# Decoder block: masked self-attention, context attention, gated feed-forward in fp32

A Trainium2 kernel in raw Bass, and a series of changes to it. Each change is traced through the code, then its result is given.

The kernel runs one decoder block over four batches as a static schedule: every engine walks the same steps from `FIRST` to `END`, eight slots a step, and `plan` gives each projection job a slot and a PSUM bank. The tensor engine computes scores, transposes, value products and projections, and builds fp32-grade products from high and low F32R halves in `three`. The vector and scalar engines empty the banks, take maxima and exponentials and apply the layer norms, while gpsimd scales probabilities, splits weights and adds residuals. The sync queue loads and stores through buffers that are reused over time, such as `xres`, `V[1]` and the bytes of `cx`, which later hold `res2`, `f_xln` and `res1`. Only counting semaphores order the engines against each other, so each queue's program order and each awaited count carry the correctness.

## The inputs

The reference program's inputs, by name, type and shape:

~~~text
x: float32 [4, 512, 512]
ctx_2048: float32 [4, 512, 512]
L0_attn_q_w: float32 [512, 512]
L0_attn_q_b: float32 [512]
L0_attn_k_w: float32 [512, 512]
L0_attn_k_b: float32 [512]
L0_attn_v_w: float32 [512, 512]
L0_attn_v_b: float32 [512]
L0_attn_o_w: float32 [512, 512]
L0_attn_o_b: float32 [512]
L0_ffn_W_up: float32 [512, 512]
L0_ffn_W_down: float32 [512, 512]
L0_ffn_W_gate: float32 [8, 512]
L0_ffn_W_expert: float32 [512, 512]
~~~

## The kernel

This version passes the check below. Parts that the changes do not touch are left out, as marked.

~~~python
from contextlib import ExitStack
import concourse.bass as bass
from concourse import mybir
ALU = mybir.AluOpType
ACT = mybir.ActivationFunctionType
F32 = mybir.dt.float32
F32R = mybir.dt.float32r
BF16 = mybir.dt.bfloat16
B, T, D, NH = 4, 512, 512, 16
HD = D // NH
PART = 128
NT = T // PART
KC = D // PART
PAIRS = NH // 2
NE = 8
SCALE = HD ** -0.5
EPS = 1e-5
MASKED = -1.0e38
BIG = 3.0e38
RS = 3 * HD
OFF = [PART * q * (q + 1) // 2 for q in range(NT + 1)]
T_ACT, T_DVE = (0, 1, 4, 5), (2, 3, 6, 7)
QL, QH, KH, KL = range(4)
def f32(ap):
    return ap.bitcast(F32)
def wait_alone(eng, sem, value, passed):
    eng.wait_ge(sem, value)
    eng.sem_inc(passed, 1)
def need(eng, sem, value):
    if value > 0:
        eng.wait_ge(sem, value)
NPS, NGS = B * PAIRS, B * KC
NP, NG = 2 * NPS, 2 * NGS
FIRST = -4
ORDER = "s" * 14 + "cscscc" + "c" * 12
IS_SELF = [k == "s" for k in ORDER]
RANK = [ORDER[:G].count(ORDER[G]) for G in range(NG)]
SELF_AT = [G for G in range(NG) if IS_SELF[G]]
CROSS_AT = [G for G in range(NG) if not IS_SELF[G]]
SELF_END = 2 * SELF_AT[-1] + 3
WQ, WK, WV, WO = range(4)
UP, EXPERT, DOWN, HID = WV, WQ, WK, WO
GSTEPS = NT + 5
GATE_AT, UP_AT, TURN_AT, EXP_AT, DOWN_AT, UNITS = 8, 12, 13, 28, 44, 60
RING = 6
L_PV = {KC * b - 3: b for b in range(1, B)}
NS, NTB = 3, 2
FEED = tuple(PAIRS * (PAIRS * (f + B + 1) + 2) + 4 for f in range(B))
def own(G):
    return 0 <= G < NG and IS_SELF[G]
def other(G):
    return 0 <= G < NG and not IS_SELF[G]
def own_rank(P):
    return 2 * RANK[P // 2] + P % 2
def feed_start(f):
    return FEED[f]
def stats_slots(j):
    z = PAIRS * PAIRS * (j - 1)
    if j <= B:
        z -= 2 * PAIRS if j == B else 0
        return [z - 8, z - 7, z, z + 1]
    if j == B + 2:
        return [z + 14, z + 15, z + 20, z + 21]
    return [z + 1, z + 5, z + 9, z + 13] if j == B + 1 else [z - 7, z - 3, z + 1, z + 5]
def norm_slots(j):
    z = PAIRS * PAIRS * (j - 1)
    if j < B:
        return [z + 16, z + 17, z + 24, z + 25]
    if j == B:
        return [z + 2, z + 3, z + 5, z + 6]
    return [z + 28, z + 29, z + 32, z + 33]
def f_stats_slots(f):
    z = PAIRS * (PAIRS * (f + B + 1) + 1)
    return [z + 1, z + 2, z + 4, z + 5]
def f_norm_slots(f):
    z = PAIRS * (PAIRS * (f + B + 1) + 2)
    return [z, z + 1, z + 2, z + 3]
END = (feed_start(B - 1) + UNITS) // PAIRS + 1
def plan():
    jobs = []
    def put(key, step, slot, slots, held=0):
        jobs.append((PAIRS * step + slot, slots, held, key))
    for n, G in enumerate(SELF_AT):
        put(("Q", n), 2 * G - 4, 4 if n and n % KC == 0 else 0, 4)
        put(("K", n), 2 * G - 3, 0, 4)
    for b in range(B):
        for t in range(NT):
            if b:
                put(("V", b, t), PAIRS * b - 3 + t, 4, 4)
                if t:
                    put(("L", b, t), PAIRS * b - 5, 4 + t + t // 3, 1)
            else:
                put(("V", b, t), t - 2, 4, 4)
            if b == B - 1:
                put(("O", b, t), SELF_END + min(t, 2), 4 * (t // 3), 4)
            elif b == B - 2:
                put(("O", b, t), (25, 28, 29, 29)[t], 4 * (t // 3), 4)
            else:
                put(("O", b, t), PAIRS * (b + 1) + 1 + t, 4 if t < 2 else 0, 4)
    for f in range(B):
        u = feed_start(f)
        put(("FG", f), 0, u + GATE_AT, 4, 3)
        for m in range(KC):
            put(("FL", f, m), 0, u + 1 + 2 * m, 1)
            put(("FU", f, m), 0, u + UP_AT + 4 * m, 4)
            put(("FE", f, m), 0, u + EXP_AT + 4 * m, 4)
            put(("FD", f, m), 0, u + DOWN_AT + 4 * m, 4)
    jobs.sort(key=lambda job: job[0])
    last, free = [None] * 2, [-10 ** 6] * 2
    bank_of, before, running, ended = {}, {}, {}, {}
    for z, slots, held, key in jobs:
        n = free.index(min(free))
        assert free[n] <= z
        bank_of[key], before[key] = n, last[n]
        last[n], free[n] = key, z + slots + held
        for part in range(slots):
            running.setdefault(z + part, []).append((key, part))
        ended.setdefault(z + slots, []).append(key)
    for b in range(1, B):
        z, key = PAIRS * (PAIRS * b - 5) + 4, ("L", b, 0)
        bank_of[key] = 2
        running.setdefault(z, []).append((key, 0))
        ended.setdefault(z + 1, []).append(key)
    spans = [sorted((z, z + slots + held, key) for z, slots, held, key in jobs if bank_of[key] == n) for n in range(2)]
    users = {n: [(z, end, key) for z, end, key in spans[n]] for n in range(2)}
    latest = {("t", n): None for n in range(NTB)}
    stamp = {("t", n): -10 ** 6 + n for n in range(NTB)}
    turn_bank, turn_before = {}, {}
    for P in range(NP):
        for i in range(PAIRS):
            z = PAIRS * P + i
            choice = [("t", n) for n in range(NTB)]
            for n in range(2):
                if z > PAIRS and all(end + 2 <= z or start >= z + 4 for start, end, key in users[n] if key[0] != "T"):
                    choice.append(("m", n))
            at = {c: max([start for start, end, key in users[c[1]] if start < z], default=-10 ** 6) if c[0] == "m" else stamp[c]
                  for c in choice}
# ... lines 138 to 153 left out
BANK_OF, BEFORE, RUNNING, ENDED, TURN_BANK, TURN_BEFORE = plan()
def decoder_block(nc, dram):
# ... lines 156 to 158 left out
    with ExitStack() as ctx:
        def sb(name, shape, dt=F32):
            return ctx.enter_context(nc.sbuf_tensor(name, shape, dt))
        def sem(name):
            return ctx.enter_context(nc.semaphore(name))
        def bank(name):
            return ctx.enter_context(nc.psum_tensor(name, [PART, T], F32))
# ... lines 166 to 168 left out
        xT_hi = sb("xT_hi", [PART, KC, T], F32R)
        xT_lo = sb("xT_lo", [PART, KC, T], F32R)
        stage = sb("stage", [PART, 2, 4, T], F32R)
        stack = sb("stack", [PART, 2, 2, 2, T], F32R)
        V = [sb("V0", [PART, NT, D]), sb("V1", [PART, NT, D])]
        xln = V[0]
        probs = sb("probs", [PART, 3, OFF[NT]])
        prob = [sb(f"prob{kb}", [PART, 4, T - PART * kb]) for kb in range(NT)]
        xt = sb("xt", [PART, NT, D])
        xres = sb("xres", [PART, NT, D])
        kraw = sb("kraw", [PART, 2, T])
        cv = sb("cv", [PART, 2, NT, PART])
        cn = sb("cn", [PART, T])
        row = sb("row", [PART, T])
        o_bias, lg = row, row
        ident = sb("ident", [PART, PART])
        mask = sb("mask", [PART, T])
        neg_half = sb("neg_half", [PART, NT])
        bias = sb("bias", [PART, 3, KC])
        g_raw = sb("g_raw", [PART, KC, NE])
        g_hi = sb("g_hi", [PART, KC, PART], F32R)
        g_lo = sb("g_lo", [PART, KC, PART], F32R)
# ... lines 191 to 206 left out
        with nc.sbuf_tensor("cx", [PART, RING, 2, T], F32R) as cx:
            pass
        res2, f_xln, res1 = sb("res2", [PART, NT, D]), sb("f_xln", [PART, NT, D]), sb("res1", [PART, NT, D])
        RES = [xt, res1, res2, xres]
        raw = [probs.rearrange("p h n -> p (h n)")[:, 0:KC * D].rearrange("p (c n) -> p c n", c=KC),
               prob[0], xres, V[1]]
        f_raw = {UP: f_xln, EXPERT: V[1], DOWN: V[1]}
        s_bank = [bank(f"s{i}") for i in range(NS)]
        t_bank = [bank(f"t{i}") for i in range(NTB)]
        pv_bank = bank("pv")
        m_bank = [bank("m0"), bank("m1")]
        first_bank = [*m_bank, pv_bank, t_bank[0]]
        x_loaded = [sem(f"x_loaded{t}") for t in range(NT)]
        w_loaded = [[sem(f"w_loaded{i}{c}") for c in range(KC)] for i in range(4)]
# ... lines 221 to 251 left out
        def copied(P, i):
            if i in T_ACT:
                return t_act, len(T_ACT) * P + T_ACT.index(i) + 1
            return t_dve, len(T_DVE) * P + T_DVE.index(i) + 1
        def emptied(key):
            kind, n, m = key if len(key) == 3 else (*key, 0)
            if kind == "T":
                return copied(n, m)
            return {"L": (lnt_lo, KC * n + m + 1), "Q": (q_lo, SELF_AT[n] + 1 if kind == "Q" else 0), "K": (k_lo, n + 1), "V": (v_out, NT * n + m + 1),
                    "O": (o_out, NT * n + m + 1), "FL": (fl_lo, KC * n + m + 1),
                    "FG": (gate_out, n + 1), "FU": (h_lo_done, KC * n + m + 1), "FE": (exp_out, NT * n + m + 1),
                    "FD": (y_done, NT * n + m + 1)}[kind]
        def score_tile(P, i):
            return s_bank[(PAIRS * P + i) % NS][:, 0:PART * (i % NT + 1)]
        def turned_tile(P, i):
            kind, n = TURN_BANK[P, i]
            return (t_bank if kind == "t" else m_bank)[n][:, 0:T - PART * (i % NT)]
        def out_bank(key):
            return [*m_bank, pv_bank][BANK_OF[key]]
        def chunk(c):
            return slice(PART * c, PART * c + PART)
        @block.sync
        def _(sp):
            def load_x(dst, src):
                for t in range(NT):
                    sp.dma_start(dst[:, t, :], src[:, t, :]).then_inc(x_loaded[t], 16)
            def load_stack(P):
                G = P // 2
                sp.wait_ge(q_lo, G + 1)
                sp.wait_ge(k_lo if IS_SELF[G] else ck_lo, RANK[G] + 1)
                for h in range(2):
                    need(sp, s_mm, PAIRS * (P - 2) + NT * (h + 1))
                    j = 2 * (P % 2) + h
                    src = stage[HD * j:HD * j + HD, G % 2]
                    for r, pick in enumerate((slice(QH, KH + 1), slice(QH, KL + 1, 2), slice(QL, KH + 1, 2))):
                        sp.dma_start(f32(stack[HD * r:HD * r + HD, P % 2, h, :, :]), f32(src[:, pick, :]))\
                            .then_inc(stack_in[P % 2][h], 16)
            def load_kraw(G):
                n = RANK[G]
                need(sp, ck_lo, n - 1)
                sp.dma_start(kraw[:, n % 2, :], ctx_k[n // KC, :, n % KC, :]).then_inc(kraw_in[n % 2], 16)
            def load_values(G):
                n = RANK[G]
                if n >= 2:
                    sp.wait_ge(pv_done, NT * (CROSS_AT[n - 2] + 1))
                sp.dma_start(cv[:, n % 2, :, :], ctx_v[n // KC][:, :, chunk(n % KC)]).then_inc(v_loaded[n % 2], 16)
            def load_weight(name, slot):
                sp.dma_start(f_raw[slot][:, :, :], dram[name].rearrange("(c p) n -> p c n", p=PART))\
                    .then_inc(f_loaded[slot], 16)
            load_x(xt, x_in[0])
            for i in (WQ, WK):
# ... lines 303 to 311 left out
            for s in range(FIRST, END):
                if 0 <= s + 2 < NP:
                    load_stack(s + 2)
                b, p = divmod(s, PAIRS)
                if p == 4 and b + 2 < B:
                    sp.wait_ge(lnt_mm, KC * (b + 2))
                    load_x(xt, x_in[b + 2])
                if s == 1:
                    sp.wait_ge(w_lo_done[WV], KC)
                    sp.dma_start(xres[:, :, :], x_in[0]).then_inc(res_loaded, 16)
                if p == 5 + b // 3 and 1 <= b < B:
                    sp.wait_ge(o_out, NT * b)
                    sp.dma_start(x2[b - 1], xres[:, :, :]).then_inc(x2_stored[b - 1], 16)
                if p == 6 + b // 3 and 1 <= b < B:
                    sp.wait_ge(x2_stored[b - 1], 16)
                    sp.dma_start(xres[:, :, :], x_in[b]).then_inc(res_loaded, 16)
                if s == 20:
                    sp.wait_ge(lnt_mm, KC * B)
                    load_x(xt, x2[0])
                if s == 30:
                    sp.wait_ge(o_mm, NT * 3)
                    sp.wait_ge(x2_stored[1], 16)
                    load_x(res1, x2[1])
                if s % 2 == 0 and other(s // 2 + 3):
                    load_kraw(s // 2 + 3)
                if s % 2 == 1 and other((s + 1) // 2):
                    load_values((s + 1) // 2)
                if s == SELF_END:
                    sp.wait_ge(pv_done, NT * (SELF_AT[-1] + 1))
                    load_weight("expert", EXPERT)
                if s == SELF_END + 3:
                    sp.wait_ge(o_mm, NT * B)
                    load_weight("upT", UP)
                    sp.wait_ge(x2_stored[2], 16)
                    load_x(res2, x2[2])
                if s == SELF_END + 3:
                    sp.wait_ge(f_lo_done, KC)
                    load_weight("downT", DOWN)
                for f in range(B - 1):
                    if s == (feed_start(f) + UNITS) // PAIRS + 1:
                        sp.wait_ge(y_done, NT * (f + 1))
                        sp.dma_start(out[f], RES[f][:, :, :]).then_inc(y_stored, 16)
            for t in range(NT):
                sp.wait_ge(y_done, NT * (B - 1) + t + 1)
                sp.dma_start(out[B - 1][:, t, :], RES[B - 1][:, t, :]).then_inc(y_stored, 16)
            sp.wait_ge(y_stored, 16 * (B - 1 + NT))
        @block.tensor
        def _(pe):
            def scores(P, i):
                h, qb = divmod(i, NT)
                if qb == 0:
                    pe.wait_ge(stack_in[P % 2][h], 48 * (P // 2 + 1))
                need(pe, s_max, PAIRS * P + i - NS + 1)
                N = PART * (qb + 1)
                nc.tensor.matmul(score_tile(P, i), stack[0:RS, P % 2, h, 0, chunk(qb)],
                                 stack[0:RS, P % 2, h, 1, 0:N], start=True, stop=True).then_inc(s_mm, 1)
            def turn(P, i):
                h, kb = divmod(i, NT)
                if kb == 0:
                    if own(P // 2):
                        pe.wait_ge(p_done, PAIRS * own_rank(P) + NT * (h + 1))
                    else:
                        pe.wait_ge(p_exp, PAIRS * P + NT * (h + 1))
                if TURN_BEFORE[P, i] is not None:
                    pe.wait_ge(*emptied(TURN_BEFORE[P, i]))
                dst = turned_tile(P, i)
                for qb in range(kb, NT):
                    mm = nc.tensor.transpose(dst[:, chunk(qb - kb)],
                                             probs[:, (2 * P + h) % 3, OFF[qb] + PART * kb:OFF[qb] + PART * kb + PART],
                                             ident[:, :])
                mm.then_inc(t_mm, 1)
            def left(G):
                if IS_SELF[G]:
                    pe.wait_ge(cx_lo_done, RANK[G] + 1)
                else:
                    pe.wait_ge(c_mul, RANK[G] + 1)
            def values(G, kb):
                n = RANK[G]
                if kb == 0:
                    if G == 0:
                        pe.wait_ge(lnt_lo, KC)
                    if G in L_PV:
                        pe.wait_ge(lnt_lo, KC * L_PV[G] + 1)
                    if G > 0:
                        left(G - 1)
                    if other(G + 2):
                        pe.wait_ge(q_lo, G + 3)
                    if not IS_SELF[G]:
                        pe.wait_ge(v_loaded[n % 2], 16 * (n // 2 + 1))
                if IS_SELF[G]:
                    pe.wait_ge(v_out, NT * (n // KC) + kb + 1)
                    v = V[n // KC % 2][:, kb, chunk(n % KC)]
                else:
                    v = cv[:, n % 2, kb, :]
                pe.wait_ge(*copied(2 * G + 1, NT + kb))
                for j in range(4):
                    mm = nc.tensor.matmul(pv_bank[HD * j:HD * j + HD, PART * kb:T], v[:, HD * j:HD * j + HD],
                                          prob[kb][:, j, :], start=(kb == 0), stop=(kb == NT - 1))
                mm.then_inc(pv_done, 1)
            def three(dst, lhs, rhs, c):
                nc.tensor.matmul(dst, lhs[1], rhs[0], start=(c == 0), stop=False)
                nc.tensor.matmul(dst, lhs[0], rhs[1], start=False, stop=False)
                return nc.tensor.matmul(dst, lhs[0], rhs[0], start=False, stop=(c == KC - 1))
            def bank_for(key):
                if BANK_OF[key] == 2:
                    left(KC * key[1] - 4)
                elif BEFORE[key] is not None:
                    pe.wait_ge(*emptied(BEFORE[key]))
                else:
                    pe.wait_ge(lnt_lo, BANK_OF[key] + 1)
            def turn_x(dst, src, c):
                for t in range(NT):
                    mm = nc.tensor.transpose(dst[:, chunk(t)], src[:, t, chunk(c)], ident[:, :])
                return mm
            def fill(key, c):
# ... lines 427 to 431 left out
                if kind == "L":
                    if m == 0:
                        pe.wait_ge(ln_done, NT * (n + 1))
                    turn_x(dst, xt, m).then_inc(lnt_mm, 1)
                elif kind in ("Q", "K"):
                    w = WQ if kind == "Q" else WK
# ... lines 438 to 445 left out
                    if c == KC - 1:
                        mm.then_inc(q_mm if kind == "Q" else k_mm, 1)
                elif kind == "V":
                    if n == 0 and m == 0:
                        pe.wait_ge(w_lo_done[WV], c + 1)
                    mm = three(dst, (xT_hi[:, c, chunk(m)], xT_lo[:, c, chunk(m)]), (w_hi[:, WV, c, :], w_lo[:, WV, c, :]), c)
                    if c == KC - 1:
                        mm.then_inc(v_mm, 1)
                elif kind == "O":
                    if n == 0 and m == 0:
# ... lines 456 to 460 left out
                    if c == KC - 1:
                        mm.then_inc(o_mm, 1)
                elif kind == "FL":
                    if m == 0:
                        pe.wait_ge(f_ln, NT * (n + 1))
                    turn_x(dst, f_xln, m).then_inc(fl_mm, 1)
                elif kind == "FG":
                    pe.wait_ge(fl_lo, KC * n + c + 1)
                    if n == 0 and c == 0:
                        pe.wait_ge(g_lo_done, 1)
                    mm = three(dst, (g_hi[:, c, :], g_lo[:, c, :]), (xT_hi[:, c, :], xT_lo[:, c, :]), c)
                    if c == KC - 1:
                        mm.then_inc(gate_mm, 1)
                elif kind == "FU":
                    if n == 0 and m == 0:
                        pe.wait_ge(f_lo_done, KC + c + 1)
                    mm = three(dst, (w_hi[:, UP, c, chunk(m)], w_lo[:, UP, c, chunk(m)]), (xT_hi[:, c, :], xT_lo[:, c, :]), c)
                    if c == KC - 1:
                        mm.then_inc(up_mm, 1)
                elif kind == "FE":
                    if n == 0 and m == 0:
                        pe.wait_ge(f_lo_done, c + 1)
                    mm = three(dst, (xT_hi[:, c, chunk(m)], xT_lo[:, c, chunk(m)]),
                               (w_hi[:, EXPERT, c, :], w_lo[:, EXPERT, c, :]), c)
                    if c == KC - 1:
                        mm.then_inc(exp_mm, 1)
                elif kind == "FD":
                    if n == 0 and m == 0:
                        pe.wait_ge(f_lo_done, 2 * KC + c + 1)
                    if m == 0:
                        pe.wait_ge(h_lo_done, KC * n + c + 1)
                    mm = three(dst, (h_hi[:, c, chunk(m)], h_lo[:, c, chunk(m)]), (w_hi[:, DOWN, c, :], w_lo[:, DOWN, c, :]), c)
                    if c == KC - 1:
                        mm.then_inc(down_mm, 1)
            def queries(G):
                n = RANK[G]
                left(G - 3)
                if n % KC == 0:
                    pe.wait_ge(ln_done, NT * (B + n // KC + 1))
                turn_x(pv_bank, xln, n % KC).then_inc(q_mm, 1)
            def back(G):
                pe.wait_ge(cn_done, RANK[G] + 1)
                for t in range(NT):
                    mm = nc.tensor.transpose(pv_bank[:, chunk(t)], cn[:, chunk(t)], ident[:, :])
                mm.then_inc(c_mm, 1)
            def turn_gate(f):
                pe.wait_ge(lg_done, f + 1)
                dst = out_bank(("FG", f))
                for t in range(NT):
                    mm = nc.tensor.transpose(dst[:, chunk(t)], lg[:, chunk(t)], ident[:, :])
                mm.then_inc(gate_t, 1)
            pe.wait_ge(made, 5)
            for t in range(NT):
                pe.wait_ge(ln_done, t + 1)
                for c in range(KC):
                    mm = nc.tensor.transpose(first_bank[c][:, chunk(t)], xt[:, t, chunk(c)], ident[:, :])
                    if t == NT - 1:
                        mm.then_inc(lnt_mm, 1)
            for s in range(FIRST, END):
                for i in range(PAIRS):
                    z = PAIRS * s + i
                    if 0 <= s + 1 < NP:
                        scores(s + 1, i)
                    for key, part in RUNNING.get(z, ()):
                        fill(key, part)
                    if s % 2 == 0 and 0 <= s // 2 - 1 < NG and i == 0:
                        for kb in range(NT):
                            values(s // 2 - 1, kb)
                    if 0 <= s < NP:
                        turn(s, i)
                    for f in range(B):
                        if z == feed_start(f) + TURN_AT:
                            turn_gate(f)
                    if s % 2 == 1 and other((s + 3) // 2) and i == 1:
                        queries((s + 3) // 2)
                    if s % 2 == 0 and other(s // 2 - 1) and i == 4:
                        back(s // 2 - 1)
        @block.vector
        def _(dve):
            def top_of(P, i):
                h, qb = divmod(i, NT)
                N = PART * (qb + 1)
                dve.wait_ge(s_mm, PAIRS * P + i + 1)
                nc.vector.tensor_tensor_reduce(probs[:, (2 * P + h) % 3, OFF[qb]:OFF[qb + 1]], score_tile(P, i),
                                               mask[:, T - N:T], -SCALE, BIG, ALU.add, ALU.min,
                                               negmax[:, P % 2, h, qb:qb + 1]).then_inc(s_max, 1)
            def turned(P, i):
                h, kb = divmod(i, NT)
                dve.wait_ge(t_mm, PAIRS * P + i + 1)
                if P % 2 == 0:
                    need(dve, pv_done, NT * (P // 2 - 1) + kb + 1)
                nc.vector.tensor_copy(prob[kb][:, 2 * (P % 2) + h, :], turned_tile(P, i)).then_inc(t_dve, 1)
            def recip(P, h):
                dve.wait_ge(p_exp, PAIRS * P + NT * (h + 1))
                nc.vector.reciprocal(rsum[:, P % 2, h, :], rowsum[:, P % 2, h, :]).then_inc(r_done, 1)
            def c_recip(G):
                dve.wait_ge(p_exp, PAIRS * 2 * (G + 1))
                nc.vector.reciprocal(c_rsum[:, G % 2, :, :], c_rowsum[:, G % 3, :, :]).then_inc(cr_done, 1)
            def ln_stats(j, t):
                if j == 2 * B - 1:
                    dve.wait_ge(o_out, NT * B)
                else:
                    dve.wait_ge(x_loaded[t], 16 * (j + 1))
                src = xt if j < B else RES[j - B]
                nc.vector.bn_stats(stats[:, t, :], src[:, t, :]).then_inc(ln_stat, 1)
                dve.wait_ge(ln_stat, NT * j + t + 1)
                nc.vector.bn_aggr(mv[:, t, :], stats[:, t, :]).then_inc(ln_mv, 1)
            def f_stats_of(f, t):
                if t == 0:
                    dve.wait_ge(c_out, KC * (f + 1))
                nc.vector.bn_stats(f_stats[:, t, :], RES[f][:, t, :]).then_inc(f_stat, 1)
                dve.wait_ge(f_stat, NT * f + t + 1)
                nc.vector.bn_aggr(f_mv[:, t, :], f_stats[:, t, :]).then_inc(f_mv_done, 1)
            def split_lo(i, c):
                dve.wait_ge(w_hi_done[i], c + 1)
                nc.vector.tensor_tensor(w_lo[:, i, c, :], raw[i][:, c, :], f32(w_hi[:, i, c, :]), ALU.subtract)\
                    .then_inc(w_lo_done[i], 1)
            def ln_norm(j, t):
                if t == 0:
                    dve.wait_ge(ln_rstd, j + 1)
                    if j == B:
                        dve.wait_ge(pv_done, NT * KC * (B - 1))
                    if j > B:
                        dve.wait_ge(q_mm, CROSS_AT[KC * (j - B) - 1] + 1)
                src = xt if j < B else RES[j - B]
                dst = xt if j < B else xln
                nc.vector.tensor_scalar(dst[:, t, :], src[:, t, :], mv[:, t, 0:1], rstd[:, t:t + 1], ALU.subtract, ALU.mult)\
                    .then_inc(ln_done, 1)
            def f_norm(f, t):
                if t == 0:
                    dve.wait_ge(f_rstd_done, f + 1)
                    if f == 0:
                        dve.wait_ge(f_lo_done, 2 * KC)
                nc.vector.tensor_scalar(f_xln[:, t, :], RES[f][:, t, :], f_mv[:, t, 0:1], f_rstd[:, t:t + 1],
                                        ALU.subtract, ALU.mult).then_inc(f_ln, 1)
            def first_lo(c):
                dve.wait_ge(lnt_hi, c + 1)
                nc.vector.tensor_tensor(xT_lo[:, c, :], first_bank[c][:, :], f32(xT_hi[:, c, :]), ALU.subtract)\
                    .then_inc(lnt_lo, 1)
            def context_lo(G):
                n = RANK[G]
                dve.wait_ge(cx_hi_done, n + 1)
                part = cx[:, n % RING]
                nc.vector.scalar_tensor_tensor(out=part[:, 1, :], in0=pv_bank[:, :], scalar=bias[:, 2, n % KC:n % KC + 1],
                                               in1=f32(part[:, 0, :]), op0=ALU.add, op1=ALU.subtract).then_inc(cx_lo_done, 1)
            def empty(key):
# ... lines 607 to 613 left out
                elif kind in ("Q", "K"):
                    w, hi, lo = (WQ, QH, QL) if kind == "Q" else (WK, KH, KL)
                    G = SELF_AT[n]
# ... lines 617 to 624 left out
                elif kind == "O":
                    dve.wait_ge(res_biased, NT * n + m + 1)
                    dve.wait_ge(o_mm, NT * n + m + 1)
                    nc.vector.tensor_tensor(xres[:, m, :], src[:, :], xres[:, m, :], ALU.add).then_inc(o_out, 1)
                elif kind == "FU":
                    dve.wait_ge(h_hi_done, KC * n + m + 1)
# ... lines 631 to 644 left out
            def query_lo(G):
                dve.wait_ge(q_hi, G + 1)
                nc.vector.tensor_tensor(stage[:, G % 2, QL, :], pv_bank[:, :], f32(stage[:, G % 2, QH, :]), ALU.subtract)\
                    .then_inc(q_lo, 1)
            def back_scaled(G):
                n = RANK[G]
                dve.wait_ge(c_mm, n + 1)
                dve.wait_ge(cr_done, n + 1)
                nc.vector.tensor_tensor(cn[:, :].rearrange("p (t j d) -> p t j d", t=NT, j=4),
                                        pv_bank[:, :].rearrange("p (t j d) -> p t j d", t=NT, j=4),
                                        c_rsum[:, G % 2, :, :].unsqueeze(3).broadcast_to([PART, NT, 4, HD]),
                                        ALU.mult).then_inc(c_mul, 1)
# ... lines 657 to 693 left out
            for s in range(FIRST, END):
                b, p = divmod(s, PAIRS)
                for i in range(PAIRS):
# ... lines 697 to 708 left out
                    for key in ENDED.get(z, ()):
                        if key[0] not in ("V", "FG", "Q", "K"):
                            empty(key)
                    if s % 2 == 0 and own(s // 2 - 1) and i == 4:
                        context_lo(s // 2 - 1)
                    if s % 2 == 1 and other((s + 3) // 2) and i == 5:
                        query_lo((s + 3) // 2)
                    if s % 2 == 0 and other(s // 2 - 1) and i == 1:
                        c_recip(s // 2 - 1)
                    if s % 2 == 0 and other(s // 2 - 1) and i == 5:
                        back_scaled(s // 2 - 1)
                    for j in range(1, 2 * B):
                        if z in stats_slots(j):
                            ln_stats(j, stats_slots(j).index(z))
                        if z in norm_slots(j):
                            ln_norm(j, norm_slots(j).index(z))
# ... lines 725 to 731 left out
        def _(act):
            def exped(P, i):
                h, qb = divmod(i, NT)
                act.wait_ge(s_max, PAIRS * P + i + 1)
                tile = probs[:, (2 * P + h) % 3, OFF[qb]:OFF[qb + 1]]
                j = 2 * (P % 2) + h
                total = rowsum[:, P % 2, h, qb:qb + 1] if own(P // 2) else c_rowsum[:, P // 2 % 3, qb, j:j + 1]
                nc.scalar.activation(tile, tile, ACT.Exp, bias=negmax[:, P % 2, h, qb:qb + 1], scale=-1.0,
                                     accum_out=total).then_inc(p_exp, 1)
            def turned(P, i):
                h, kb = divmod(i, NT)
                act.wait_ge(t_mm, PAIRS * P + i + 1)
                if P % 2 == 0 and h == 0:
                    need(act, pv_done, NT * (P // 2 - 1) + kb + 1)
                nc.scalar.activation(prob[kb][:, 2 * (P % 2) + h, :], turned_tile(P, i), ACT.Copy).then_inc(t_act, 1)
            def split_hi(i, c):
                act.wait_ge(w_loaded[i][c], 16)
                nc.scalar.activation(w_hi[:, i, c, :], raw[i][:, c, :], ACT.Copy).then_inc(w_hi_done[i], 1)
            def context_hi(G):
                n = RANK[G]
                act.wait_ge(pv_done, NT * (G + 1))
                if IS_SELF[G]:
                    if n >= RING:
                        act.wait_ge(o_mm, NT * ((n - RING) // KC + 1))
                    nc.scalar.activation(cx[:, n % RING, 0, :], pv_bank[:, :], ACT.Identity,
                                         bias=bias[:, 2, n % KC:n % KC + 1]).then_inc(cx_hi_done, 1)
                else:
                    need(act, c_out, n)
                    nc.scalar.activation(cn[:, :], pv_bank[:, :], ACT.Copy).then_inc(cn_done, 1)
            def empty(key):
                kind, n = key[0], key[1]
                m = key[2] if len(key) == 3 else 0
                src = out_bank(key)[:, :]
                if kind in ("L", "FL"):
                    act.wait_ge(lnt_mm if kind == "L" else fl_mm, KC * n + m + 1)
                    nc.scalar.activation(xT_hi[:, m, :], src, ACT.Copy).then_inc(lnt_hi if kind == "L" else fl_hi, 1)
                elif kind in ("Q", "K"):
                    w, hi = (WQ, QH) if kind == "Q" else (WK, KH)
                    G = SELF_AT[n]
# ... lines 771 to 790 left out
            def query_hi(G):
                act.wait_ge(q_mm, G + 1)
                act.wait_ge(stack_in[1][1], 48 * (G - 1))
                nc.scalar.activation(stage[:, G % 2, QH, :], pv_bank[:, :], ACT.Copy).then_inc(q_hi, 1)
            for c in range(KC):
                split_hi(WQ, c)
# ... lines 797 to 833 left out
        def _(pool):
            def scaled(P, h, qb):
                if qb == 0:
                    pool.wait_ge(r_done, 2 * own_rank(P) + h + 1)
                tile = probs[:, (2 * P + h) % 3, OFF[qb]:OFF[qb + 1]]
                nc.gpsimd.tensor_scalar(tile, tile, rsum[:, P % 2, h, qb:qb + 1], 0.0, ALU.mult, ALU.add).then_inc(p_done, 1)
            def ln_scale(j):
                pool.wait_ge(ln_mv, NT * (j + 1))
                nc.gpsimd.tensor_scalar(veps[:, :], mv[:, :, 1], EPS, None, ALU.add).then_inc(ln_eps, 1)
                pool.wait_ge(ln_eps, j + 1)
                nc.gpsimd.tensor_tensor(rstd[:, :], veps[:, :], neg_half[:, 0:NT], ALU.pow).then_inc(ln_rstd, 1)
            def f_scale(f):
                pool.wait_ge(f_mv_done, NT * (f + 1))
                nc.gpsimd.tensor_scalar(f_veps[:, :], f_mv[:, :, 1], EPS, None, ALU.add).then_inc(f_eps, 1)
                pool.wait_ge(f_eps, f + 1)
                nc.gpsimd.tensor_tensor(f_rstd[:, :], f_veps[:, :], neg_half[:, 0:NT], ALU.pow).then_inc(f_rstd_done, 1)
            def biased(b, t):
                if t == 0:
                    pool.wait_ge(res_loaded, 16 * (b + 1))
                nc.gpsimd.tensor_tensor(xres[:, t, :], xres[:, t, :], o_bias[:, :], ALU.add).then_inc(res_biased, 1)
            def keys(G):
                n = RANK[G]
                pool.wait_ge(kraw_in[n % 2], 16 * (n // 2 + 1))
                for i in range(2):
                    for h in range(2):
                        pool.wait_ge(stack_in[i][h], 48 * (G - 1))
                nc.gpsimd.tensor_copy(stage[:, G % 2, KH, :], kraw[:, n % 2, :]).then_inc(ck_hi, 1)
                pool.wait_ge(ck_hi, n + 1)
                nc.gpsimd.tensor_tensor(stage[:, G % 2, KL, :], kraw[:, n % 2, :], f32(stage[:, G % 2, KH, :]),
                                        ALU.subtract).then_inc(ck_lo, 1)
            def added(G):
                n = RANK[G]
                pool.wait_ge(c_mul, n + 1)
                part = RES[n // KC][:, :, chunk(n % KC)]
                nc.gpsimd.tensor_tensor(part, cn[:, :].rearrange("p (t n) -> p t n", t=NT), part, ALU.add).then_inc(c_out, 1)
            def split_lo(i, c, done):
                pool.wait_ge(w_hi_done[i], c + 1)
                nc.gpsimd.tensor_tensor(w_lo[:, i, c, :], raw[i][:, c, :], f32(w_hi[:, i, c, :]), ALU.subtract)\
                    .then_inc(done, 1)
            def f_split(n, slot, c):
                if c == 0:
                    pool.wait_ge(f_loaded[slot], 16)
                    if slot == EXPERT:
                        pool.wait_ge(q_mm, SELF_AT[-1] + 1)
                    else:
                        pool.wait_ge(v_mm if slot == UP else k_mm, NGS)
                nc.gpsimd.tensor_copy(w_hi[:, slot, c, :], f_raw[slot][:, c, :]).then_inc(f_hi_done, 1)
                pool.wait_ge(f_hi_done, KC * n + c + 1)
                nc.gpsimd.tensor_tensor(w_lo[:, slot, c, :], f_raw[slot][:, c, :], f32(w_hi[:, slot, c, :]), ALU.subtract)\
                    .then_inc(f_lo_done, 1)
            nc.gpsimd.memset(neg_half[:, :], -0.5).then_inc(made, 1)
            nc.gpsimd.memset(ident[:, :], 0.0).then_inc(made, 1)
            nc.gpsimd.memset(mask[:, :], 0.0).then_inc(made, 1)
            pool.wait_ge(made, 3)
# ... lines 888 to 901 left out
            for s in range(FIRST, END):
                b, p = divmod(s, PAIRS)
                if own(s // 2):
                    for qb in range(NT):
                        scaled(s, 1, qb)
                if s % 2 == 1 and other((s - 3) // 2):
                    added((s - 3) // 2)
                if s % 2 == 0 and other(s // 2 + 2):
                    keys(s // 2 + 2)
                for j in range(1, 2 * B):
                    if s == stats_slots(j)[-1] // PAIRS + 1:
                        ln_scale(j)
                for f in range(B):
                    if s == f_stats_slots(f)[-1] // PAIRS:
                        f_scale(f)
                if 3 <= s < 3 + NT:
                    biased(0, s - 3)
                for t in range(NT):
                    if PAIRS * 2 - 1 <= s - t < NPS - 1 and (s - t) % PAIRS == 7:
                        biased((s - t) // PAIRS, t)
                    if s == NPS + t // 2:
                        biased(B - 1, t)
                if s == NPS - 8:
                    nc.gpsimd.memset(f32(g_hi[:, :, :]), 0.0).then_inc(g_cleared, 1)
                if s == NPS - 7:
                    nc.gpsimd.memset(f32(g_lo[:, :, :]), 0.0).then_inc(g_cleared, 1)
                if s == NPS:
                    pool.wait_ge(g_hi_done, 1)
                    nc.gpsimd.tensor_tensor(g_lo[:, :, 0:NE], g_raw[:, :, :], f32(g_hi[:, :, 0:NE]), ALU.subtract)\
                        .then_inc(g_lo_done, 1)
                for n, slot in enumerate((EXPERT, UP, DOWN)):
                    for c in range(KC):
                        if s == SELF_END + 1 + ((0, 1, 1, 1), (3, 3, 4, 4), (5, 5, 6, 6))[n][c]:
                            f_split(n, slot, c)
                if own((s + 1) // 2):
                    for qb in range(NT):
                        scaled(s + 1, 0, qb)
def kernel(**inputs):
    import numpy as _np
    import concourse.bacc as _bacc
    from concourse.bass_utils import run_bass_kernel_spmd as _run
    nc = _bacc.Bacc("TRN2", target_bir_lowering=False, num_devices=1, dynamic_dma_scratch_size=512)
    a = {k: _np.asarray(v) for k, v in inputs.items()}
    rows = B * T
    def column(v):
        return v.reshape(KC, PART).T
# ... lines 948 to 958 left out
    dram = {k: nc.dram_tensor(f"in_{k}", list(v.shape), F32, kind="ExternalInput").ap() for k, v in laid.items()}
    dram["x2"] = nc.dram_tensor("x2", [rows, D], F32, kind="Internal").ap()
    dram["out"] = nc.dram_tensor("out", [rows, D], F32, kind="ExternalOutput").ap()
# ... lines 962 to 965 left out
~~~

## The check

Each version is built for the chip and then run in the instruction-level simulator with its race detector on. The run must end, and the outputs must be finite and agree with the reference within bounds. A version can fail by a data race (a PSUM bank conflict among them), a semaphore race, a deadlock, NaN or inf, wrong values, a read of memory that it has not written, or a refusal by the build. The simulator fills memory that was never written with NaN and refuses most reads of bytes that still belong to an earlier tile.

## Change 1, to the kernel above

~~~diff
--- before.py
+++ after.py
@@ -267,7 +267,7 @@
             kind, n = TURN_BANK[P, i]
             return (t_bank if kind == "t" else m_bank)[n][:, 0:T - PART * (i % NT)]
         def out_bank(key):
-            return [*m_bank, pv_bank][BANK_OF[key]]
+            return [*m_bank, pv_bank, *s_bank, *t_bank][BANK_OF[key]]
         def chunk(c):
             return slice(PART * c, PART * c + PART)
         @block.sync
@@ -319,12 +319,14 @@
                 if s == 1:
                     sp.wait_ge(w_lo_done[WV], KC)
                     sp.dma_start(xres[:, :, :], x_in[0]).then_inc(res_loaded, 16)
-                if p == 5 + b // 3 and 1 <= b < B:
-                    sp.wait_ge(o_out, NT * b)
-                    sp.dma_start(x2[b - 1], xres[:, :, :]).then_inc(x2_stored[b - 1], 16)
-                if p == 6 + b // 3 and 1 <= b < B:
-                    sp.wait_ge(x2_stored[b - 1], 16)
-                    sp.dma_start(xres[:, :, :], x_in[b]).then_inc(res_loaded, 16)
+                for n in range(1, B):
+                    first = PAIRS * n + 5 if n < B - 1 else NPS + 1
+                    if s == first:
+                        sp.wait_ge(o_out, NT * n)
+                        sp.dma_start(x2[n - 1], xres[:, :, :]).then_inc(x2_stored[n - 1], 16)
+                    if s == first + 1:
+                        sp.wait_ge(x2_stored[n - 1], 16)
+                        sp.dma_start(xres[:, :, :], x_in[n]).then_inc(res_loaded, 16)
                 if s == 20:
                     sp.wait_ge(lnt_mm, KC * B)
                     load_x(xt, x2[0])
~~~

The change appends `s_bank` and `t_bank` to the list in `out_bank` and moves the last store and reload of `xres` from steps 30 and 31 to 33 and 34. Two things are to be checked: whether the sync queue reaches that reload without needing gpsimd work behind the `res_loaded` wait of `biased(B - 1, 0)`, and whether `x2_stored[2]` is still posted ahead of the load of `res2`.

The printed lines of `plan` give a job bank 0 or 1, or 2 for `("L", b, 0)`. The longer list keeps `*m_bank, pv_bank` at those indices, so `out_bank` returns the same banks. For n = 1 and 2 the store and reload stay at steps 13, 14, 21 and 22; only n = 3 moves.

gpsimd stops at step 32 in `biased(3, 0)` until `res_loaded` is 64. Up to the reload the sync queue needs `o_out` 12, from `O(2, 3)` ending at slot 240, and the counts of `load_stack(36)`. `ck_lo` 3 comes from `keys(18)`, which step 32 places before `biased`. `q_lo` 19 comes from `query_lo(18)` at slot 269, and `s_mm` 280 from scores in tensor step 33. Turns in steps 32 and 33 belong to cross group 16 and wait for `p_exp`; `p_done` is first needed by `turn(34, 0)` at slot 272. None of this lies behind `biased(3, 0)`.

The store at step 33 posts `x2_stored[2]`. The load of `res2` at step 40 waits for its full 16, and the first addition that needs the new `xres` bias is emptied at slot 300.

Verdict: it passes the check.

Result: the version passed the check.

## Change 2, to the kernel above

This one passes the check and is taken as given; a later change starts from it.

~~~diff
--- before.py
+++ after.py
@@ -479,7 +479,7 @@
                         mm.then_inc(up_mm, 1)
                 elif kind == "FE":
                     if n == 0 and m == 0:
-                        pe.wait_ge(f_lo_done, c + 1)
+                        pe.wait_ge(f_lo_done, KC + c + 1)
                     mm = three(dst, (xT_hi[:, c, chunk(m)], xT_lo[:, c, chunk(m)]),
                                (w_hi[:, EXPERT, c, :], w_lo[:, EXPERT, c, :]), c)
                     if c == KC - 1:
@@ -503,6 +503,15 @@
                 for t in range(NT):
                     mm = nc.tensor.transpose(pv_bank[:, chunk(t)], cn[:, chunk(t)], ident[:, :])
                 mm.then_inc(c_mm, 1)
+            def turn_last():
+                f = B - 1
+                for t in range(NT):
+                    pe.wait_ge(f_ln, NT * f + t + 1)
+                    for m in range(KC):
+                        dst = out_bank(("FL", f, m))
+                        mm = nc.tensor.transpose(dst[:, chunk(t)], f_xln[:, t, chunk(m)], ident[:, :])
+                        if t == NT - 1:
+                            mm.then_inc(fl_mm, 1)
             def turn_gate(f):
                 pe.wait_ge(lg_done, f + 1)
                 dst = out_bank(("FG", f))
~~~

## Change 3, to the kernel above

~~~diff
--- before.py
+++ after.py
@@ -328,7 +328,7 @@
                 if s == 20:
                     sp.wait_ge(lnt_mm, KC * B)
                     load_x(xt, x2[0])
-                if s == 30:
+                if s == 32:
                     sp.wait_ge(o_mm, NT * 3)
                     sp.wait_ge(x2_stored[1], 16)
                     load_x(res1, x2[1])
@@ -338,14 +338,16 @@
                     load_values((s + 1) // 2)
                 if s == SELF_END:
                     sp.wait_ge(pv_done, NT * (SELF_AT[-1] + 1))
+                    load_weight("upT", UP)
+                if s == SELF_END + 3:
+                    sp.wait_ge(f_lo_done, KC)
                     load_weight("expert", EXPERT)
-                if s == SELF_END + 3:
+                if s == SELF_END + 4:
                     sp.wait_ge(o_mm, NT * B)
-                    load_weight("upT", UP)
                     sp.wait_ge(x2_stored[2], 16)
                     load_x(res2, x2[2])
-                if s == SELF_END + 3:
-                    sp.wait_ge(f_lo_done, KC)
+                if s == SELF_END + 6:
+                    sp.wait_ge(f_lo_done, 2 * KC)
                     load_weight("downT", DOWN)
                 for f in range(B - 1):
                     if s == (feed_start(f) + UNITS) // PAIRS + 1:
~~~

The change loads `res1` two steps later and reorders the sync queue's weight loads to `upT`, `expert`, `downT`, with `expert` and `downT` waiting on `f_lo_done`. Two things are to be checked: whether `f_split` consumes `f_loaded` in an order these loads can satisfy, and whether the `upT` load writes `f_xln` only after the last `O` matmuls have read the `cx` bytes beneath it.

`f_split` still runs over `(EXPERT, UP, DOWN)`, so at gpsimd step 38 its first wait is for `f_loaded[EXPERT]`. The `expert` load now stands at sync step 40 behind `sp.wait_ge(f_lo_done, KC)`, and only `f_split` raises `f_lo_done`. These two would wait for each other. The `upT` load is issued three steps earlier, at step 37, so its fault is met first.

`f_raw[UP]` is `f_xln`. `cx` takes 24576 bytes per partition; after its release `res2`, `f_xln` and `res1` take 8192 each. `f_xln` therefore lies on ring slots 2 and 3 of `cx`. Group 17 has rank 15 and uses ring slot 15 % 6 = 3.

The wait right in front of the load is for `pv_done` 72, which `values(17, 3)` posts. `context_hi(17)` starts after that same count and fills `cx[:, 3, 0]`; then `context_lo(17)`, after `cx_hi_done` 16, reads it on the vector engine. The `O(3, t)` jobs come later still, and the wait for `o_mm` 16 now stands at step 41. The write of `f_xln` is unordered against `context_lo(17)`'s read of `cx`, which is a data race.

Verdict: it fails with a data race.

Result: the version failed with a data race.

~~~text
RaceCondition: Single-core race (core 0)
WRITE(f_xln) without proper synchronization with prior op READ(cx) which is DVE instruction #974, but this WRITE is only synchronized with DVE instructions through #973. The current op is SDMA packets on HWDGE queue of SP (qSPDynamicHW) engines 0,1,2,3,4,5,6,7,8,9,10,11,12,13,14,15 (#302 on engine 0).
Prior Instruction I-8050 : DVE TensorScalarPtr wait:S[cx_hi_done]>=16 out=[dt.float32r@cx_set+3584:[[6144, 128], [1, 512]]] in=[dt.float32@pv_set:[[512, 128], [1, 512]], dt.float32@bias_set+11:[[12, 128], [1, 1]], dt.float32@cx_set+3072:[[6144, 128], [1, 512]]] op0=AluOpType.add reverse0=False op1=AluOpType.subtract reverse1=False apply_transpose=False is_tensor_scalar_addr=False is_scalar_tensor_tensor=True is_tensor_tensor_scan=False negate_second_output=False  update:S[cx_lo_done]++1
[cut]
~~~

## Change 4, to the kernel above

~~~diff
--- before.py
+++ after.py
@@ -172,6 +172,8 @@
         stack = sb("stack", [PART, 2, 2, 2, T], F32R)
         V = [sb("V0", [PART, NT, D]), sb("V1", [PART, NT, D])]
         xln = V[0]
+        with nc.sbuf_tensor("turn_in", [PART, 3, OFF[NT]], F32R) as turn_in:
+            pass
         probs = sb("probs", [PART, 3, OFF[NT]])
         prob = [sb(f"prob{kb}", [PART, 4, T - PART * kb]) for kb in range(NT)]
         xt = sb("xt", [PART, NT, D])
@@ -181,6 +183,8 @@
         cn = sb("cn", [PART, T])
         row = sb("row", [PART, T])
         o_bias, lg = row, row
+        with nc.sbuf_tensor("turn_ident", [PART, PART], F32R) as turn_ident:
+            pass
         ident = sb("ident", [PART, PART])
         mask = sb("mask", [PART, T])
         neg_half = sb("neg_half", [PART, NT])
@@ -376,9 +380,9 @@
                     pe.wait_ge(*emptied(TURN_BEFORE[P, i]))
                 dst = turned_tile(P, i)
                 for qb in range(kb, NT):
-                    mm = nc.tensor.transpose(dst[:, chunk(qb - kb)],
-                                             probs[:, (2 * P + h) % 3, OFF[qb] + PART * kb:OFF[qb] + PART * kb + PART],
-                                             ident[:, :])
+                    mm = nc.tensor.transpose(dst[:, chunk(qb - kb)].bitcast(F32R),
+                                             turn_in[:, (2 * P + h) % 3, OFF[qb] + PART * kb:OFF[qb] + PART * kb + PART],
+                                             turn_ident[:, :])
                 mm.then_inc(t_mm, 1)
             def left(G):
                 if IS_SELF[G]:
~~~

The change declares `turn_in` and `turn_ident` as F32R tensors, released just before `probs` and `ident` are allocated, and makes `turn` transpose through them into an F32R view of its bank. Two things are to be checked: whether `turn_in` and `turn_ident` cover exactly the bytes of `probs` and `ident`, and whether an F32R transpose of data written as F32 is accepted and keeps the needed precision.

`turn_in` has the shape `[PART, 3, OFF[NT]]`, with `OFF[NT]` = 1280, hence 15360 bytes per partition; `probs`, allocated right after its release, has the same shape and a four-byte type. `turn_ident` and `ident` are both `[PART, PART]`, 512 bytes. Each pair covers the same bytes.

The names differ in who writes. `ident` is filled through `nc.gpsimd.memset(ident[:, :], 0.0)` and what follows under `made`; `probs` is filled by `top_of`, `exped` and `scaled`. No printed line writes `turn_in` or `turn_ident`. The overlay on `cx` is another case, because `cx` and `f_xln` are each written through their own name before they are read. Here the first `turn(0, 0)` reads `turn_ident`, a released tensor, whose bytes belong to `ident`. The check refuses such a read.

As to precision, the Trainium skill's PSUM page states that transposes write the input dtype uncast, and both types are four bytes wide. What the run breaks is the simulator's rule on tensors: both names cover the same bytes, but the run ends at the first `turn`.

Verdict: it reads memory that it has not written, or goes out of bounds.

Result: the version read memory that it had not written, or went out of bounds.

~~~text
RuntimeError: Attempt to read data for sbuf tensor turn_ident (id: 26) accessed memory that's potentially conflicting with
  - ident (line 161, 
~~~

## Change 5, on top of change 2

~~~diff
--- before.py
+++ after.py
@@ -60,7 +60,7 @@
         z -= 2 * PAIRS if j == B else 0
         return [z - 8, z - 7, z, z + 1]
     if j == B + 2:
-        return [z + 14, z + 15, z + 20, z + 21]
+        return [z + 24, z + 25, z + 28, z + 29]
     return [z + 1, z + 5, z + 9, z + 13] if j == B + 1 else [z - 7, z - 3, z + 1, z + 5]
 def norm_slots(j):
     z = PAIRS * PAIRS * (j - 1)
@@ -68,6 +68,8 @@
         return [z + 16, z + 17, z + 24, z + 25]
     if j == B:
         return [z + 2, z + 3, z + 5, z + 6]
+    if j == B + 2:
+        return [z + 32, z + 33, z + 36, z + 37]
     return [z + 28, z + 29, z + 32, z + 33]
 def f_stats_slots(f):
     z = PAIRS * (PAIRS * (f + B + 1) + 1)
@@ -101,7 +103,8 @@
         u = feed_start(f)
         put(("FG", f), 0, u + GATE_AT, 4, 3)
         for m in range(KC):
-            put(("FL", f, m), 0, u + 1 + 2 * m, 1)
+            if f < B - 1:
+                put(("FL", f, m), 0, u + 1 + 2 * m, 1)
             put(("FU", f, m), 0, u + UP_AT + 4 * m, 4)
             put(("FE", f, m), 0, u + EXP_AT + 4 * m, 4)
             put(("FD", f, m), 0, u + DOWN_AT + 4 * m, 4)
@@ -121,6 +124,10 @@
         bank_of[key] = 2
         running.setdefault(z, []).append((key, 0))
         ended.setdefault(z + 1, []).append(key)
+    for m in range(KC):
+        key = ("FL", B - 1, m)
+        bank_of[key] = 3 + m
+        ended.setdefault(feed_start(B - 1) + 2 + m, []).append(key)
     spans = [sorted((z, z + slots + held, key) for z, slots, held, key in jobs if bank_of[key] == n) for n in range(2)]
     users = {n: [(z, end, key) for z, end, key in spans[n]] for n in range(2)}
     latest = {("t", n): None for n in range(NTB)}
@@ -210,7 +217,7 @@
         RES = [xt, res1, res2, xres]
         raw = [probs.rearrange("p h n -> p (h n)")[:, 0:KC * D].rearrange("p (c n) -> p c n", c=KC),
                prob[0], xres, V[1]]
-        f_raw = {UP: f_xln, EXPERT: V[1], DOWN: V[1]}
+        f_raw = {UP: V[1], EXPERT: V[1], DOWN: V[1]}
         s_bank = [bank(f"s{i}") for i in range(NS)]
         t_bank = [bank(f"t{i}") for i in range(NTB)]
         pv_bank = bank("pv")
@@ -267,7 +274,7 @@
             kind, n = TURN_BANK[P, i]
             return (t_bank if kind == "t" else m_bank)[n][:, 0:T - PART * (i % NT)]
         def out_bank(key):
-            return [*m_bank, pv_bank][BANK_OF[key]]
+            return [*m_bank, pv_bank, *s_bank, *t_bank][BANK_OF[key]]
         def chunk(c):
             return slice(PART * c, PART * c + PART)
         @block.sync
@@ -338,14 +345,15 @@
                     load_values((s + 1) // 2)
                 if s == SELF_END:
                     sp.wait_ge(pv_done, NT * (SELF_AT[-1] + 1))
+                    load_weight("upT", UP)
+                if s == SELF_END + 3:
+                    sp.wait_ge(f_lo_done, KC)
                     load_weight("expert", EXPERT)
-                if s == SELF_END + 3:
                     sp.wait_ge(o_mm, NT * B)
-                    load_weight("upT", UP)
                     sp.wait_ge(x2_stored[2], 16)
                     load_x(res2, x2[2])
-                if s == SELF_END + 3:
-                    sp.wait_ge(f_lo_done, KC)
+                if s == SELF_END + 6:
+                    sp.wait_ge(f_lo_done, 2 * KC)
                     load_weight("downT", DOWN)
                 for f in range(B - 1):
                     if s == (feed_start(f) + UNITS) // PAIRS + 1:
@@ -473,7 +481,7 @@
                         mm.then_inc(gate_mm, 1)
                 elif kind == "FU":
                     if n == 0 and m == 0:
-                        pe.wait_ge(f_lo_done, KC + c + 1)
+                        pe.wait_ge(f_lo_done, c + 1)
                     mm = three(dst, (w_hi[:, UP, c, chunk(m)], w_lo[:, UP, c, chunk(m)]), (xT_hi[:, c, :], xT_lo[:, c, :]), c)
                     if c == KC - 1:
                         mm.then_inc(up_mm, 1)
@@ -537,12 +545,14 @@
                             values(s // 2 - 1, kb)
                     if 0 <= s < NP:
                         turn(s, i)
+                    if z == feed_start(B - 1) + 1:
+                        turn_last()
                     for f in range(B):
                         if z == feed_start(f) + TURN_AT:
                             turn_gate(f)
                     if s % 2 == 1 and other((s + 3) // 2) and i == 1:
                         queries((s + 3) // 2)
-                    if s % 2 == 0 and other(s // 2 - 1) and i == 4:
+                    if s % 2 == 0 and other(s // 2 - 1) and i == (4 if s < NP else 3):
                         back(s // 2 - 1)
         @block.vector
         def _(dve):
@@ -599,7 +609,7 @@
                 if t == 0:
                     dve.wait_ge(f_rstd_done, f + 1)
                     if f == 0:
-                        dve.wait_ge(f_lo_done, 2 * KC)
+                        dve.wait_ge(o_mm, NT * B)
                 nc.vector.tensor_scalar(f_xln[:, t, :], RES[f][:, t, :], f_mv[:, t, 0:1], f_rstd[:, t:t + 1],
                                         ALU.subtract, ALU.mult).then_inc(f_ln, 1)
             def first_lo(c):
@@ -724,7 +734,7 @@
                         query_lo((s + 3) // 2)
                     if s % 2 == 0 and other(s // 2 - 1) and i == 1:
                         c_recip(s // 2 - 1)
-                    if s % 2 == 0 and other(s // 2 - 1) and i == 5:
+                    if s % 2 == 0 and other(s // 2 - 1) and i == (5 if s < NP else 4):
                         back_scaled(s // 2 - 1)
                     for j in range(1, 2 * B):
                         if z in stats_slots(j):
@@ -918,7 +928,7 @@
                 if s % 2 == 0 and other(s // 2 + 2):
                     keys(s // 2 + 2)
                 for j in range(1, 2 * B):
-                    if s == stats_slots(j)[-1] // PAIRS + 1:
+                    if s == stats_slots(j)[-1] // PAIRS + (j != B + 2):
                         ln_scale(j)
                 for f in range(B):
                     if s == f_stats_slots(f)[-1] // PAIRS:
@@ -938,9 +948,9 @@
                     pool.wait_ge(g_hi_done, 1)
                     nc.gpsimd.tensor_tensor(g_lo[:, :, 0:NE], g_raw[:, :, :], f32(g_hi[:, :, 0:NE]), ALU.subtract)\
                         .then_inc(g_lo_done, 1)
-                for n, slot in enumerate((EXPERT, UP, DOWN)):
+                for n, slot in enumerate((UP, EXPERT, DOWN)):
                     for c in range(KC):
-                        if s == SELF_END + 1 + ((0, 1, 1, 1), (3, 3, 4, 4), (5, 5, 6, 6))[n][c]:
+                        if s == SELF_END + 1 + ((0, 1, 1, 1), (4, 4, 5, 5), (7, 7, 8, 8))[n][c]:
                             f_split(n, slot, c)
                 if own((s + 1) // 2):
                     for qb in range(NT):
~~~

The change transposes the last batch's `f_xln` through `turn_last` into `s_bank` and `t_bank[0]`, passes all three feed-forward weights through `V[1]` with `upT` first, and retimes some layer-norm and `back` slots. Two things are to be checked: whether those banks have been fully read before `turn_last` writes them, and whether each `V[1]` load follows the previous weight's split and matches the `f_lo_done` counts awaited.

`bank_of[key] = 3 + m` selects `s_bank[0]` to `s_bank[2]` and `t_bank[0]`. `turn_last` stands at slot 533. The last scores are pair 63's, in step 62; `turn(63, 4)` waits for `p_exp` 512, and `exped(63, 7)` posts it only after `s_max` 512, so all score tiles are read. `values(31, kb)` at slot 512 waits for `copied(63, 4 + kb)`, up to `t_act` 256 and `t_dve` 256, so every turned tile is read. `fl_mm` gets 12 increments from `fill` and four from `turn_last`.

`upT` enters `V[1]` after `pv_done` 72, the last self group's read. `f_split` now counts `UP` 1 to 4, `EXPERT` 5 to 8, `DOWN` 9 to 12. The loads of `expert` and `downT` wait for 4 and 8, and `FU`, `FE` and `FD` wait from 1, 5 and 9. `f_xln` still overlies `cx`, and `f_norm(0, 0)` waits for `o_mm` 16.

`ln_stats(6, t)` ends at slot 349, on a `res2` loaded at sync step 40; `ln_scale(6)` runs at step 43 and `ln_norm(6, 0)` at slot 352. `back(31)` at 515 and `back_scaled(31)` at 516 follow `values(31)`.

Verdict: it passes the check.

Result: the version passed the check.

## Change 6, on top of change 5

~~~diff
--- before.py
+++ after.py
@@ -45,7 +45,7 @@
 RING = 6
 L_PV = {KC * b - 3: b for b in range(1, B)}
 NS, NTB = 3, 2
-FEED = tuple(PAIRS * (PAIRS * (f + B + 1) + 2) + 4 for f in range(B))
+FEED = tuple(PAIRS * (PAIRS * (f + B + 1) + 2) + 4 + 4 * (f // 2) for f in range(B))
 def own(G):
     return 0 <= G < NG and IS_SELF[G]
 def other(G):
@@ -61,14 +61,14 @@
         return [z - 8, z - 7, z, z + 1]
     if j == B + 2:
         return [z + 24, z + 25, z + 28, z + 29]
-    return [z + 1, z + 5, z + 9, z + 13] if j == B + 1 else [z - 7, z - 3, z + 1, z + 5]
+    return [z + 17, z + 20, z + 24, z + 25] if j == B + 1 else [z - 7, z - 3, z + 1, z + 5]
 def norm_slots(j):
     z = PAIRS * PAIRS * (j - 1)
     if j < B:
         return [z + 16, z + 17, z + 24, z + 25]
     if j == B:
         return [z + 2, z + 3, z + 5, z + 6]
-    if j == B + 2:
+    if j <= B + 2:
         return [z + 32, z + 33, z + 36, z + 37]
     return [z + 28, z + 29, z + 32, z + 33]
 def f_stats_slots(f):
@@ -94,9 +94,9 @@
             else:
                 put(("V", b, t), t - 2, 4, 4)
             if b == B - 1:
-                put(("O", b, t), SELF_END + min(t, 2), 4 * (t // 3), 4)
+                put(("O", b, t), SELF_END + t, 0, 4)
             elif b == B - 2:
-                put(("O", b, t), (25, 28, 29, 29)[t], 4 * (t // 3), 4)
+                put(("O", b, t), (25, 28, 29, 31)[t], 4 * (t // 3), 4)
             else:
                 put(("O", b, t), PAIRS * (b + 1) + 1 + t, 4 if t < 2 else 0, 4)
     for f in range(B):
@@ -326,16 +326,18 @@
                 if s == 1:
                     sp.wait_ge(w_lo_done[WV], KC)
                     sp.dma_start(xres[:, :, :], x_in[0]).then_inc(res_loaded, 16)
-                if p == 5 + b // 3 and 1 <= b < B:
-                    sp.wait_ge(o_out, NT * b)
-                    sp.dma_start(x2[b - 1], xres[:, :, :]).then_inc(x2_stored[b - 1], 16)
-                if p == 6 + b // 3 and 1 <= b < B:
-                    sp.wait_ge(x2_stored[b - 1], 16)
-                    sp.dma_start(xres[:, :, :], x_in[b]).then_inc(res_loaded, 16)
+                for n in range(1, B):
+                    first = PAIRS * n + 5 if n < B - 1 else NPS + 1
+                    if s == first:
+                        sp.wait_ge(o_out, NT * n)
+                        sp.dma_start(x2[n - 1], xres[:, :, :]).then_inc(x2_stored[n - 1], 16)
+                    if s == first + 1:
+                        sp.wait_ge(x2_stored[n - 1], 16)
+                        sp.dma_start(xres[:, :, :], x_in[n]).then_inc(res_loaded, 16)
                 if s == 20:
                     sp.wait_ge(lnt_mm, KC * B)
                     load_x(xt, x2[0])
-                if s == 30:
+                if s == 32:
                     sp.wait_ge(o_mm, NT * 3)
                     sp.wait_ge(x2_stored[1], 16)
                     load_x(res1, x2[1])
@@ -349,6 +351,7 @@
                 if s == SELF_END + 3:
                     sp.wait_ge(f_lo_done, KC)
                     load_weight("expert", EXPERT)
+                if s == SELF_END + 4:
                     sp.wait_ge(o_mm, NT * B)
                     sp.wait_ge(x2_stored[2], 16)
                     load_x(res2, x2[2])
@@ -928,7 +931,7 @@
                 if s % 2 == 0 and other(s // 2 + 2):
                     keys(s // 2 + 2)
                 for j in range(1, 2 * B):
-                    if s == stats_slots(j)[-1] // PAIRS + (j != B + 2):
+                    if s == stats_slots(j)[-1] // PAIRS + (j not in (B + 1, B + 2)):
                         ln_scale(j)
                 for f in range(B):
                     if s == f_stats_slots(f)[-1] // PAIRS:
~~~

The change delays the later `FEED` starts, the statistics and norms of `B + 1`, some `O` jobs, the last `xres` store and reload, and the `res1` and `res2` loads. Two things are to be checked: whether the sync queue reaches the reload without gpsimd work queued behind `biased(B - 1, 0)`, and whether the moved `O` jobs raise `o_mm` before any `cx` slot they read is overwritten.

gpsimd reaches `biased(3, 0)` at step 32 and waits for `res_loaded` 64, which the reload at sync step 34 supplies. On the way sync needs `o_mm` 12 from `O(2, 3)` at slots 252 to 255, then `o_out` 12 from vector slot 256, with `res_biased` 12 dating from step 26. `load_stack(36)` needs `ck_lo` 3 from `keys(18)`, ahead of `biased` in step 32, and `q_lo` 19 from vector slot 269. Turns in steps 32 and 33 wait for `p_exp`, and `ln_norm(5, 0)` stands at slot 288, so none of this needs gpsimd work behind the wait.

Batch 2's contexts have ranks 8 to 11, ring slots 2 to 5. Ranks 14 and 15 rewrite slots 2 and 3, and `context_hi` waits there for `o_mm` 12; `O(2, 3)` precedes `values(15)` at slot 256. `res1` covers slots 4 and 5 and waits for 12 too. Batch 3 uses slots 0 to 3; the `res2` load at step 41 and `f_norm(0, 0)` at slot 336 wait for 16, complete after slot 323.

The `B + 1` statistics end at slot 281, before the norms at 288.

Verdict: it passes the check.

Result: the version passed the check.

## Change 7, on top of change 5

~~~diff
--- before.py
+++ after.py
@@ -60,7 +60,7 @@
         z -= 2 * PAIRS if j == B else 0
         return [z - 8, z - 7, z, z + 1]
     if j == B + 2:
-        return [z + 24, z + 25, z + 28, z + 29]
+        return [z + 14, z + 15, z + 20, z + 21]
     return [z + 1, z + 5, z + 9, z + 13] if j == B + 1 else [z - 7, z - 3, z + 1, z + 5]
 def norm_slots(j):
     z = PAIRS * PAIRS * (j - 1)
@@ -68,7 +68,7 @@
         return [z + 16, z + 17, z + 24, z + 25]
     if j == B:
         return [z + 2, z + 3, z + 5, z + 6]
-    if j == B + 2:
+    if j <= B + 2:
         return [z + 32, z + 33, z + 36, z + 37]
     return [z + 28, z + 29, z + 32, z + 33]
 def f_stats_slots(f):
@@ -94,9 +94,9 @@
             else:
                 put(("V", b, t), t - 2, 4, 4)
             if b == B - 1:
-                put(("O", b, t), SELF_END + min(t, 2), 4 * (t // 3), 4)
+                put(("O", b, t), SELF_END + t, 0, 4)
             elif b == B - 2:
-                put(("O", b, t), (25, 28, 29, 29)[t], 4 * (t // 3), 4)
+                put(("O", b, t), (25, 28, 29, 31)[t], 4 * (t // 3), 4)
             else:
                 put(("O", b, t), PAIRS * (b + 1) + 1 + t, 4 if t < 2 else 0, 4)
     for f in range(B):
@@ -326,16 +326,18 @@
                 if s == 1:
                     sp.wait_ge(w_lo_done[WV], KC)
                     sp.dma_start(xres[:, :, :], x_in[0]).then_inc(res_loaded, 16)
-                if p == 5 + b // 3 and 1 <= b < B:
-                    sp.wait_ge(o_out, NT * b)
-                    sp.dma_start(x2[b - 1], xres[:, :, :]).then_inc(x2_stored[b - 1], 16)
-                if p == 6 + b // 3 and 1 <= b < B:
-                    sp.wait_ge(x2_stored[b - 1], 16)
-                    sp.dma_start(xres[:, :, :], x_in[b]).then_inc(res_loaded, 16)
+                for n in range(1, B):
+                    first = PAIRS * n + 5 if n < B - 1 else NPS + 1
+                    if s == first:
+                        sp.wait_ge(o_out, NT * n)
+                        sp.dma_start(x2[n - 1], xres[:, :, :]).then_inc(x2_stored[n - 1], 16)
+                    if s == first + 1:
+                        sp.wait_ge(x2_stored[n - 1], 16)
+                        sp.dma_start(xres[:, :, :], x_in[n]).then_inc(res_loaded, 16)
                 if s == 20:
                     sp.wait_ge(lnt_mm, KC * B)
                     load_x(xt, x2[0])
-                if s == 30:
+                if s == 32:
                     sp.wait_ge(o_mm, NT * 3)
                     sp.wait_ge(x2_stored[1], 16)
                     load_x(res1, x2[1])
@@ -349,6 +351,7 @@
                 if s == SELF_END + 3:
                     sp.wait_ge(f_lo_done, KC)
                     load_weight("expert", EXPERT)
+                if s == SELF_END + 4:
                     sp.wait_ge(o_mm, NT * B)
                     sp.wait_ge(x2_stored[2], 16)
                     load_x(res2, x2[2])
@@ -928,7 +931,7 @@
                 if s % 2 == 0 and other(s // 2 + 2):
                     keys(s // 2 + 2)
                 for j in range(1, 2 * B):
-                    if s == stats_slots(j)[-1] // PAIRS + (j != B + 2):
+                    if s == stats_slots(j)[-1] // PAIRS + (j not in (B + 1, B + 2)):
                         ln_scale(j)
                 for f in range(B):
                     if s == f_stats_slots(f)[-1] // PAIRS:
@@ -938,7 +941,7 @@
                 for t in range(NT):
                     if PAIRS * 2 - 1 <= s - t < NPS - 1 and (s - t) % PAIRS == 7:
                         biased((s - t) // PAIRS, t)
-                    if s == NPS + t // 2:
+                    if s == NPS + 3 + t // 2:
                         biased(B - 1, t)
                 if s == NPS - 8:
                     nc.gpsimd.memset(f32(g_hi[:, :, :]), 0.0).then_inc(g_cleared, 1)
~~~

The change moves the `B + 2` statistics earlier and the `B + 1` norms, some `O` jobs, the last `xres` store and reload, `biased(B - 1, t)`, and the `res1` and `res2` loads later. Two things are to be checked: whether the `res1` and `res2` loads need no vector work behind the `ln_stats` waits on them, and whether `biased(B - 1, t)` runs between the reload and the final `O` additions.

`ln_stats(5, 0)` stands at vector slot 257 and needs the `res1` load of sync step 32. That load waits for `x2_stored[1]`, posted from step 21, and for `o_mm` 12. `O(2, 3)` now runs at slots 252 to 255, and the vector empties it at slot 256, itself waiting for `o_mm` 12. `scores(32, 7)`, which `load_stack(34)` needs as `s_mm` 264, precedes its last part on the tensor queue. `Q(15)` and `K(15)` end at slots 244 and 252. For `res2`, at step 41, `O(3, 3)` is emptied at slot 324 and `ln_stats(6, 0)` stands at 334; `x2_stored[2]` was posted from step 33, and `load_stack(43)` needs `query_lo(21)` at slot 317.

The reload stands at sync step 34 and needs `ck_lo` 3 from `keys(18)` at gpsimd step 32. `biased(3, t)` now runs at steps 35 and 36 and waits for `res_loaded` 64. `ln_scale(5)` at step 33 is ahead of it, so `ln_norm(5, 0)` at slot 288 does not depend on it. The additions of `O(3, t)` at slots 300, 308, 316 and 324 wait for `res_biased` 13 to 16, so each bias is in place first.

Verdict: it passes the check.

Result: the version passed the check.
